# A change to a kernel

A Trainium2 kernel in raw Bass. Each change is traced through the code before it is run; then its result is given, and at the end why.

## The inputs

The reference program's inputs, by name, type and shape:

~~~text
x: float32 [4, 512, 512]
ctx_2048: float32 [4, 512, 512]
L0_ffn_attn_norm_w: float32 [512]
L0_ffn_q_w: float32 [2048, 512]
L0_ffn_k_w: float32 [512, 512]
L0_ffn_v_w: float32 [512, 512]
L0_ffn_o_w: float32 [512, 2048]
L0_ffn_q_norm_w: float32 [128]
L0_ffn_k_norm_w: float32 [128]
L0_ffn_ffn_norm_w: float32 [512]
L0_ffn_gate_w: float32 [8, 512]
L0_ffn_wg: float32 [8, 352, 512]
L0_ffn_wu: float32 [8, 352, 512]
L0_ffn_wd: float32 [8, 512, 352]
~~~

## The kernel

This version passes the check below. Parts that the changes do not touch are left out, as marked.

~~~python
import concourse.bass as bass
from concourse import mybir
from contextlib import ExitStack
F32 = mybir.dt.float32
F32R = mybir.dt.float32r
BF16 = mybir.dt.bfloat16
U32 = mybir.dt.uint32
I32 = mybir.dt.int32
ALU = mybir.AluOpType
ACT = mybir.ActivationFunctionType
AX = mybir.AxisListType
B, S, D = 4, 512, 512
P = 128
NT = B * S // P
TT = S // P
KC = D // P
HD = 128
HQ, HKV = 16, 4
G = HQ // HKV
# ... lines 20 to 24 left out
RSQRT_MAGIC = float(0x5F3759DF)
# ... lines 26 to 39 left out
    def chain(self, ins):
        self.done(ins)
        self.wait()
# ... lines 43 to 138 left out
RING_E = 2
# ... lines 140 to 143 left out
RING_W = 3
# ... lines 145 to 174 left out
def mixer(nc, x, ctxT, w_attn, wqkvo, wexp, wx_dram, qn, kn, cos, sin, w_ffn, gate_d, ident_d, mask_d, dispf_d, ident, logits, wcolf, extra, last_acc,
          x2_saved, hid_added, f_in, shifted, exped, weighed, extra_saved, row_dram, out):
    with ExitStack() as ctx:
        def sb(name, shape, dt=F32):
            return ctx.enter_context(nc.sbuf_tensor(name, shape, dt))
        def sem(name):
            return ctx.enter_context(nc.semaphore(name))
        NCH, QKV = 10, 6
        R = G * HD + HD
# ... lines 184 to 192 left out
        r2, hms = sb("r2", [P, NT]), sb("hms", [P, NT])
        acc = [last_acc] + [sb(f"acc{i}", [P, TT, D]) for i in range(1, RING_X)]
        w = [sb(f"w_{n}", [P, NCH, CH], F32R) for n in ("hi", "lo")]
# ... lines 196 to 198 left out
        hT = [sb(f"hT_{n}", [P, KC, S], F32R) for n in ("hi", "lo")]
        rot = [sb(f"rot{i}", [P, R]) for i in range(2)]
        r = sb("r", [P, TT, R])
        qT = [sb(f"qT_{n}", [P, G, S], F32R) for n in ("hi", "lo")]
        kT = [[sb(f"kT{i}_{n}", [P, S], F32R) for n in ("hi", "lo")] for i in range(2)]
# ... lines 204 to 206 left out
        aT = [sb(f"aT_{n}", [P, RING_A, S], F32R) for n in ("hi", "lo")]
        ssum, rn = sb("ssum", [P, TT, G + 1]), sb("rn", [P, TT, G + 1])
        n1, n2, n15 = (sb(n, [P, TT * (G + 1)]) for n in ("n1", "n2", "n15"))
        nscale = [sb(f"nscale{i}", [P, TT, G]) for i in range(2)]
        bias, total, rtotal = sb("bias", [P, G * TT]), sb("total", [P, G * TT]), sb("rtotal", [P, G * TT])
        NB = KC * TT
        cb = sb("cb", [P, KC, S])
        camax, camaxall, cinv, cscale = (sb(n, [P, NB]) for n in ("camax", "camaxall", "cinv", "cscale"))
# ... lines 215 to 231 left out
        bank = [ctx.enter_context(nc.psum_tensor(f"bank{i}", [P, S], F32)) for i in range(8)]
        AUX, SC, PT, PV = 2, 3, 5, 7
        TR = (PT, PT + 1, AUX, PT, AUX)
        FIRST_T, FIRST_P = (PT, PT + 1, AUX, PV), (0, 1, SC, SC + 1)
        const_in, table_in, table_step = sem("const_in"), sem("table_in"), sem("table_step")
        stage_in = [sem(f"stage_in{i}") for i in range(RING_W)]
        wq_in, wkv_in, wo_in = ([sem(f"{n}{i}") for i in range(2)] for n in ("wq_in", "wkv_in", "wo_in"))
        q_saved, kv_saved, o_saved = ([sem(f"{n}{i}") for i in range(2)] for n in ("q_saved", "kv_saved", "o_saved"))
        ehi_saved, elo_saved = [sem(f"ehi_saved{i}") for i in range(RING_E)], [sem(f"elo_saved{i}") for i in range(RING_W)]
# ... lines 241 to 244 left out
        q_rotated, kv_rotated, rope_added, k_ready = sem("q_rotated"), sem("kv_rotated"), sem("rope_added"), sem("k_ready")
        qk_tr, qk_hi, qk_lo = sem("qk_tr"), sem("qk_hi"), sem("qk_lo")
        scored, biased, exp_done, inverted = sem("scored"), sem("biased"), sem("exp_done"), sem("inverted")
        prob_ready, prob3_ready, norm_seed, norm_done, pool_own = (sem(n) for n in ("prob_ready", "prob3_ready", "norm_seed", "norm_done", "pool_own"))
# ... lines 249 to 252 left out
        camax_done, callmax_done, cinv_ready, cv_ready, cr_ready, cd_ready = (sem(n) for n in (
            "camax_done", "callmax_done", "cinv_ready", "cv_ready", "cr_ready", "cd_ready"))
        norm1_ready, xhat_ready, ainv_ready, xv_ready, xr_ready, xd_ready = (sem(n) for n in (
            "norm1_ready", "xhat_ready", "ainv_ready", "xv_ready", "xr_ready", "xd_ready"))
        xt_done, xT_ready, xp_done, x1_ready, norm2_ready, r2_ready = (sem(n) for n in (
# ... lines 258 to 287 left out
        def _(sp):
# ... lines 289 to 296 left out
            def load_ctx(f):
                if f:
                    sp.wait_ge(xp_done, TT * f)
                for k in range(KC):
                    sp.dma_start(cb[:, k, :], ctxT[f, k * P:(k + 1) * P, :]).then_inc(c_in[k], 16)
            def load_raw(n):
                kind, j, c = RAW[n]
                if n >= RING_W:
                    old, oj, oc = RAW[n - RING_W]
                    if old == "q":
                        sp.wait_ge(wqkv_lo, QKV * oj + oc + 1)
                    else:
                        sp.wait_ge(wo_lo, G * oj + oc + 1)
                sp.dma_start(stage[n % RING_W], wqkvo[j, c if kind == "q" else QKV + c, :, :]).then_inc(stage_in[n % RING_W], 16)
            def load_exp(m):
                n = NRAW + m
                if m < RING_W:
                    sp.wait_ge(wo_lo, NIT - RING_W + m + 1)
                else:
                    sp.wait_ge(elo_saved[n % RING_W], 16 * ((m - RING_W) // RING_W + 1))
                e, (at, cols, _) = m // len(PIECES), PIECES[m % len(PIECES)]
                sp.dma_start(stage[n % RING_W][:, 0:cols], wexp[e, :, at:at + cols]).then_inc(stage_in[n % RING_W], 16)
            def save_exp(m):
# ... lines 320 to 323 left out
                sp.dma_start(wx_dram[e, 1, :, at:at + cols], stage[(NRAW + m) % RING_W][:, 0:cols]).then_inc(elo_saved[(NRAW + m) % RING_W], 16)
            def save_split(g, lo, hi, saved):
                for i in range(2):
                    sp.dma_start(ws_dram[g, i, :, lo * CH:hi * CH], (wqkv(g, i) if hi <= QKV else w[i])[:, lo:hi, :].rearrange("p c n -> p (c n)").bitcast(F32)).then_inc(saved[i], 16)
            def load_split(g, lo, hi, saved, landed):
                for i in range(2):
                    sp.wait_ge(saved[i], 16 * HKV if lo >= QKV else 16 * (HKV - 1))
                    if g == 0 and hi <= QKV:
                        sp.wait_ge(first_saved[i], 32)
                    sp.dma_start(w[i][:, lo:hi, :].rearrange("p c n -> p (c n)").bitcast(F32), ws_dram[g, i, :, lo * CH:hi * CH]).then_inc(landed[i], 16)
# ... lines 334 to 336 left out
            def load_kv(j):
                sp.wait_ge(projkv, TT * j)
                load_split(j % HKV, KC, QKV, kv_saved, wkv_in)
            def load_o(j):
                sp.wait_ge(o_done, TT * j)
                load_split(j % HKV, QKV, NCH, o_saved, wo_in)
            def save_qkv(j):
                sp.wait_ge(wqkv_lo, QKV * (j + 1))
                save_split(j, 0, KC, q_saved if j else first_saved)
                save_split(j, KC, QKV, kv_saved if j else first_saved)
            def save_o(j):
                sp.wait_ge(wo_lo, G * (j + 1))
                save_split(j, QKV, NCH, o_saved)
# ... lines 350 to 356 left out
            load_x(0)
            load_ctx(0)
            for n in range(RING_W):
                load_raw(n)
            for dst, src in ((mask_sb[:, :], mask_d), (wcolf[:, :], w_ffn), (gate[:, :, :], gate_d)):
# ... lines 362 to 369 stand in the diff
            save_qkv(0)
            for it in range(NIT):
                b, g = divmod(it, HKV)
                if it + 1 < HKV:
                    save_qkv(it + 1)
                if g == 0 and 1 <= b and b + 1 < B:
                    load_x(b + 1)
                if it == 0:
                    for n in range(12, 18):
                        load_raw(n)
                if it == 1:
                    for n in range(18, 25):
                        load_raw(n)
                    save_o(0)
                    for n in range(25, 28):
                        load_raw(n)
                if 2 <= it <= HKV:
                    for n in range(28 + G * (it - 2), 28 + G * (it - 1)):
                        load_raw(n)
                if g == HKV - 1 and b:
                    save_x2(b - 1)
                for h in range(G):
                    for place in range(1, 4):
                        for kind, m in units(it, h, place):
                            if kind == "ew":
                                save_exp(m)
                                if m + RING_W < NPIECE:
# ... lines 397 to 409 left out
                if it == NIT - 2:
                    sp.wait_ge(xp_done, NT)
                    sp.dma_start(cb[:, 3, 0:NF * E], dispf_d[:, E * NT:E * NT + NF * E]).then_inc(f_in, 16)
# ... lines 413 to 422 left out
            for i in range(RING_W):
                sp.wait_ge(elo_saved[i], 16 * ((NPIECE - (i - NRAW) % RING_W + RING_W - 1) // RING_W))
        @block.gpsimd
        def _(pool):
# ... lines 427 to 433 left out
            def add_rope(j, t):
                if j == 0:
                    pool.wait_ge(kv_rotated, t + 1)
                    nc.gpsimd.tensor_tensor(r[:, t, G * HD:R], r[:, t, G * HD:R], rot[t % 2][:, G * HD:R], ALU.add).then_inc(rope_added, 1)
                    return
                pool.wait_ge(kv_rotated, TT * j + t + 1)
                nc.gpsimd.tensor_tensor(r[:, t, :], r[:, t, :], rot[t % 2][:, :], ALU.add).then_inc(rope_added, 1)
            def add_first(t):
                pool.wait_ge(q_rotated, t + 1)
                nc.gpsimd.tensor_tensor(r[:, t, 0:G * HD], r[:, t, 0:G * HD], rot[t % 2][:, 0:G * HD], ALU.add).then_inc(first_added, 1)
            def newton(j):
                own = Steps(pool, pool_own, 1 + NEWTON_STEPS * (j - 1))
                y, half = rn[:, :, :].rearrange("p t h -> p (t h)"), ssum[:, :, :].rearrange("p t h -> p (t h)")
                pool.wait_ge(norm_seed, j + 1)
                for i in range(3):
                    own.chain(nc.gpsimd.tensor_tensor(n1[:, :], y, y, ALU.mult))
                    own.chain(nc.gpsimd.tensor_tensor(n2[:, :], n1[:, :], half, ALU.mult))
                    own.chain(nc.gpsimd.tensor_tensor(n1[:, :], n15[:, :], n2[:, :], ALU.subtract))
                    if i < 2:
                        own.chain(nc.gpsimd.tensor_tensor(y, y, n1[:, :], ALU.mult))
                nc.gpsimd.tensor_tensor(y, y, n1[:, :], ALU.mult).then_inc(norm_done, 1)
                assert own.n == NEWTON_STEPS
            def normalise(it, h, q):
                pool.wait_ge(inverted, 16 * it + 4 * h + q + 1)
                p = prob[(G * it + h) % (LAG + 1)][:, P_AT[q]:P_AT[q] + KEYS[q]]
                nc.gpsimd.tensor_tensor(p, p, rtotal[:, 4 * h + q:4 * h + q + 1].broadcast_to([P, KEYS[q]]), ALU.mult).then_inc(prob_ready, 1)
            def tables():
                pool.wait_ge(table_in, 16 * 3)
                pool.wait_ge(const_in, 16 * 6)
                pool.wait_ge(cr_ready, KC)
# ... lines 464 to 466 left out
                for n in "qk":
                    nc.gpsimd.tensor_tensor(wneg[n], zero, hrow[n][:, H:HD], ALU.subtract).then_inc(table_step, 1)
                pool.wait_ge(table_step, 3)
                c3, s3 = cos_sb.rearrange("p (t h) -> p t h", h=H), sin_sb.rearrange("p (t h) -> p t h", h=H)
                for n in "qk":
                    for a in range(2):
                        sl = slice(a * H, (a + 1) * H)
                        other = hrow[n][:, 0:H] if a else wneg[n]
# ... lines 475 to 485 stand in the diff
                if g == 1 and b:
                    add_hidden(b - 1)
                for h in range(G):
                    normalise(it, h, 0)
                    normalise(it, h, 1)
# ... lines 491 to 499 left out
        def _(pe):
            def transposes_x(f, t, after=None):
                n = TT * f + t
                pe.wait_ge(xd_ready, n + 1)
                if f and t in (0, 3):
                    pe.wait_ge(qk_lo, (G + 1) * (HKV * (f - 1) + (2 if t == 0 else 3)))
                if f and t:
                    pe.wait_ge(x1_ready, n)
                for k in range(KC):
                    last = nc.tensor.transpose(tr_bank(f, t)[:, k * P:(k + 1) * P], (xw[t % 2] if f else first_rows[t])[:, k * P:(k + 1) * P], ident[:, :])
                last.then_inc(xt_done, 1)
            def product_x(f, t):
                n = TT * f + t
                pe.wait_ge(xT_ready, n + 1)
                pe.wait_ge(cd_ready, KC * (f + 1))
                for k in range(KC):
                    last = nc.tensor.matmul(bank[AUX][:, :], xT[:, k, :], cb[:, k, :], start=(k == 0), stop=(k == KC - 1))
                last.then_inc(xp_done, 1)
            def first_maxima():
                pe.wait_ge(camax_done, KC)
# ... lines 520 to 534 stand in the diff
                pe.wait_ge(x1_ready, TT * (f + 1))
                if f and t:
                    pe.wait_ge(hlo_ready, n)
                for k in range(KC):
                    last = nc.tensor.transpose(tr_bank(f, t)[:, k * P:(k + 1) * P], acc[f % RING_X][:, t, k * P:(k + 1) * P], ident[:, :])
                last.then_inc(ht_done, 1)
            def transposes_r(rb, t):
# ... lines 542 to 546 left out
                for k in range(KC):
                    last = nc.tensor.transpose(bank[AUX][:, k * P:(k + 1) * P], acc[rb % RING_X][:, t, k * P:(k + 1) * P], ident[:, :])
                last.then_inc(rt_done, 1)
            def last_transposes(t):
# ... lines 551 to 554 left out
                for k in range(KC):
                    last = nc.tensor.transpose(bank[AUX + t][:, k * P:(k + 1) * P], acc[(B - 1) % RING_X][:, t, k * P:(k + 1) * P], ident[:, :])
                last.then_inc(rt_done, 1)
            def last_route(t):
# ... lines 559 to 561 left out
                for k in range(KC):
                    last = nc.tensor.matmul(bank[PV][:, t * E:(t + 1) * E], r[:, t, k * P:(k + 1) * P], gate[:, k, :], start=(k == 0), stop=(k == KC - 1))
                last.then_inc(rl_done, 1)
            def route(rb, t):
                pe.wait_ge(tok_ready, TT * rb + t + 1)
                pe.wait_ge(gate_ready, 1)
                for k in range(KC):
                    last = nc.tensor.matmul(bank[AUX][:, 0:E], xT[:, k, :], gate[:, k, :], start=(k == 0), stop=(k == KC - 1))
                last.then_inc(rl_done, 1)
            def project(j, t, kv):
                b = j // HKV
                if j == 0:
                    pe.wait_ge(hlo_ready, t + 1)
                elif t == 0 and not kv:
                    pe.wait_ge(hlo_ready, TT * (b + 1))
                if t == 0 and j < HKV:
                    pe.wait_ge(wqkv_lo, QKV * j + (QKV if kv else KC))
                elif t == 0:
                    for i in range(2):
                        pe.wait_ge(wkv_in[i] if kv else wq_in[i], 16 * (j - HKV + 1))
# ... lines 582 to 588 stand in the diff
                    for n, (a, c) in enumerate(SPLITS):
                        last = nc.tensor.matmul(o, hT[a][:, k, t * P:(t + 1) * P], wkv(j, c, k) if kv else wq(j, c, k),
                                                start=(k == 0 and n == 0), stop=(k == KC - 1 and n == 2))
                last.then_inc(projkv if kv else projq, 1)
            def transpose_qk(j, i):
                it = j - 1
                if i == 1 and j == 0:
                    pe.wait_ge(first_added, TT)
                if i == 0:
                    pe.wait_ge(k_ready, j + 1)
                    need(pe, pt_copied, 16 * it + 4 * (G - LAG))
                if i == 2 and j:
                    b, g = divmod(it, HKV)
                    if g == 1 and b + 1 < B:
                        pe.wait_ge(x1_ready, TT * (b + 1) + 3)
                    if g == 2 and b + 1 < B:
                        pe.wait_ge(hlo_ready, TT * (b + 2))
                    if g == HKV - 1 and b:
                        pe.wait_ge(lg_ready, TT * b)
                if i >= 2:
                    need(pe, qk_lo, (G + 1) * j + {2: 0, 3: 1, 4: 3}[i])
                at = G * HD if i == 0 else (i - 1) * HD
                for t in range(TT):
                    last = nc.tensor.transpose(bank[TR[i]][:, t * P:(t + 1) * P], r[:, t, at:at + HD], ident[:, :])
                last.then_inc(qk_tr, 1)
# ... lines 614 to 630 left out
            def values(s, j):
# ... lines 632 to 637 left out
                nc.tensor.matmul(bank[PV][:, j * P:S], v[it % (LAG + 1)][:, j, :], pT[:, PT_AT[j]:PT_AT[j] + QS[j]],
                                 start=(j == 0), stop=(j == TT - 1)).then_inc(pv_step, 1)
            def output(o, t):
# ... lines 641 to 650 left out
                need(pe, o_added, TT * o + t - 1)
                for h in range(G):
                    for n, (a, c) in enumerate(SPLITS):
                        last = nc.tensor.matmul(bank[t % 2][:, :], aT[a][:, (G * o + h) % RING_A, t * P:(t + 1) * P], wo(c, h),
                                                start=(h == 0 and n == 0), stop=(h == G - 1 and n == 2))
# ... lines 656 to 671 stand in the diff
                work = {"q": lambda t: project(it + 1, t, False), "kv": lambda t: project(it + 1, t, True), "o": lambda t: output(it - 1, t),
                        "t": lambda i: transpose_qk(it + 1, i), "u": lambda i: transpose_qk(it, i),
                        "xt": lambda t: transposes_x(b + 1, t), "xp": lambda t: product_x(b + 1, t), "ht": lambda t: transposes_h(b + 1, t),
                        "rt": lambda t: transposes_r(b - 1, t), "rl": lambda t: route(b - 1, t)}
                def fill(h, place):
# ... lines 677 to 720 left out
        def _(act):
# ... lines 722 to 736 left out
            def dequantise_rows(f, t):
                act.wait_ge(xr_ready, TT * f + t + 1)
                row, back = (xw[t % 2], ascale[t % 2]) if f else (first_rows[t], ascale_all[:, t, :])
                for k in range(KC):
                    sl = slice(k * P, (k + 1) * P)
                    last = nc.scalar.activation(row[:, sl], row[:, sl], ACT.Copy, scale=back[:, k:k + 1])
                last.then_inc(xd_ready, 1)
            def copy_xT(f, t):
                n = TT * f + t
                act.wait_ge(xt_done, n + 1)
                if f:
                    act.wait_ge(xp_done, n)
                need(act, rl_done, TT * (f - 2))
                nc.scalar.activation(xT[:, :, :].rearrange("p k n -> p (k n)") if f else r[:, t, 0:D], tr_bank(f, t)[:, :], ACT.Copy).then_inc(xT_ready, 1)
            def scale_ctx(f, k):
                act.wait_ge(cinv_ready, f + 1)
                for n in range(TT):
                    sl = slice(n * P, (n + 1) * P)
                    last = nc.scalar.activation(cb[:, k, sl], cb[:, k, sl], ACT.Copy, scale=cinv[:, k * TT + n:k * TT + n + 1])
                last.then_inc(cv_ready, 1)
            def dequantise_ctx(f, k):
                act.wait_ge(cr_ready, KC * f + k + 1)
                for n in range(TT):
                    sl = slice(n * P, (n + 1) * P)
                    last = nc.scalar.activation(cb[:, k, sl], cb[:, k, sl], ACT.Copy, scale=cscale[:, k * TT + n:k * TT + n + 1])
                last.then_inc(cd_ready, 1)
# ... lines 763 to 770 left out
            def hi_qkv(j, c):
                n = RAW.index(("q", j, c))
                act.wait_ge(stage_in[n % RING_W], 16 * (n // RING_W + 1))
                if j >= 2:
                    act.wait_ge(projq if c < KC else projkv, TT * j)
                    act.wait_ge(q_saved[0] if c < KC else kv_saved[0], 16 * (j - 1))
                for sl, scale_w in pieces(c):
                    last = nc.scalar.activation(wqkv(j, 0)[:, c, sl], stage[n % RING_W][:, sl], ACT.Copy, scale=scale_w)
                last.then_inc(wqkv_hi, 1)
            def hi_o(j, c):
                n = RAW.index(("o", j, c))
                act.wait_ge(stage_in[n % RING_W], 16 * (n // RING_W + 1))
                need(act, o_done, TT * j)
                need(act, o_saved[0], 16 * j)
                nc.scalar.activation(w[0][:, QKV + c, :], stage[n % RING_W], ACT.Copy).then_inc(wo_hi, 1)
            def hi_exp(m):
                n, (_, cols, k) = NRAW + m, PIECES[m % len(PIECES)]
                act.wait_ge(stage_in[n % RING_W], 16 * (n // RING_W + 1))
# ... lines 789 to 804 left out
            def last_copy(t):
                act.wait_ge(rt_done, NT - TT + t + 1)
                act.wait_ge(qk_tr, (G + 1) * NIT)
                nc.scalar.activation(r[:, t, 0:D], bank[AUX + t][:, :], ACT.Copy).then_inc(tok_ready, 1)
            def copy_tok(rb, t):
# ... lines 810 to 812 left out
                nc.scalar.activation(xT[:, :, :], bank[AUX][:, :].rearrange("p (k n) -> p k n", n=P), ACT.Copy).then_inc(tok_ready, 1)
            def square_q(j, t):
                act.wait_ge(projq, TT * j + t + 1)
                if j:
                    act.wait_ge(rope_added, TT * j + t - 1)
# ... lines 818 to 823 left out
            def square_kv(j, t):
                b = j // HKV
                act.wait_ge(projkv, TT * j + t + 1)
                if t == 0:
                    act.wait_ge(r2_ready, b + 1)
                if j == 0:
                    need(act, rope_added, t - 1)
                nc.scalar.activation(v[j % (LAG + 1)][:, t, :], kv_bank(j, t)[:, HD:2 * HD], ACT.Copy, scale=r2[:, b * TT + t:b * TT + t + 1])
                nc.scalar.activation(rot[t % 2][:, G * HD:R], kv_bank(j, t)[:, 0:HD], ACT.Square, accum_out=ssum[:, t, G:G + 1]).then_inc(kv_squared, 1)
# ... lines 833 to 837 left out
            def copy_p(s, j):
                act.wait_ge(pt_tr, 4 * s + j + 1)
                need(act, pv_step, 4 * s + j - 3)
                nc.scalar.activation(pT[:, PT_AT[j]:PT_AT[j] + QS[j]], bank[PT + j % 2][:, 0:QS[j]], ACT.Copy).then_inc(pt_copied, 1)
            def hi_attn(s):
# ... lines 843 to 847 left out
                nc.scalar.activation(aT[0][:, s % RING_A, :], bank[PV][:, :], ACT.Copy).then_inc(at_hi, 1)
            def hi_qk(j, i):
                act.wait_ge(qk_tr, (G + 1) * j + i + 1)
                o = kT[j % 2][0][:, :] if i == 0 else qT[0][:, i - 1, :]
                nc.scalar.activation(o, bank[TR[i]][:, :], ACT.Copy).then_inc(qk_hi, 1)
            for dst, src in ((ident[:, :], ident_d), (wcol[:, :], w_attn), (cos_sb, cos), (sin_sb, sin),
                             (hrow["q"], qn.rearrange("(a d) -> a d", a=1).broadcast_to([P, HD])),
                             (hrow["k"], kn.rearrange("(a d) -> a d", a=1).broadcast_to([P, HD]))):
                act.dma_start(dst, src).then_inc(const_in, 16)
            for t in range(TT):
# ... lines 858 to 893 stand in the diff
                work = {"q": lambda t: square_q(it + 1, t), "kv": lambda t: square_kv(it + 1, t),
                        "t": lambda i: hi_qk(it + 1, i), "u": lambda i: hi_qk(it, i),
                        "xh": lambda t: normalised(b + 1, t), "xv": lambda t: scale_rows(b + 1, t), "xd": lambda t: dequantise_rows(b + 1, t),
                        "xt": lambda t: copy_xT(b + 1, t), "cv": lambda k: scale_ctx(b + 1, k), "cd": lambda k: dequantise_ctx(b + 1, k),
                        "yh": lambda t: hidden(b + 1, t), "ht": lambda t: hi_h(b + 1, t),
                        "rs": lambda t: square_rows(b - 1, t), "rt": lambda t: copy_tok(b - 1, t),
                        "wq": lambda c: hi_qkv(it + 2, c), "wo": lambda c: hi_o(it - 1, c), "ew": hi_exp}
# ... lines 901 to 937 left out
        def _(dve):
# ... lines 939 to 967 left out
            def first_ctx_maxima(k):
                dve.wait_ge(c_in[k], 16)
                nc.vector.tensor_reduce(camax[:, k * TT:(k + 1) * TT], cb[:, k, :].rearrange("p (n d) -> p n d", d=P), AX.X, ALU.max,
                                        apply_absolute_value=True).then_inc(camax_done, 1)
            def first_spread():
                dve.wait_ge(cm_turned, 1)
                nc.vector.tensor_reduce(cmx[:, :], bank[PV][0:NB, 0:P], AX.X, ALU.max).then_inc(cm_row, 1)
                dve.wait_ge(cm_row, 1)
                nc.vector.tensor_copy(cmb[:, :], cmx[:, :].broadcast_to([NB, P])).then_inc(cm_spread, 1)
            def round_fp8(z):
                own.chain(nc.vector.tensor_scalar(xm[:, :].bitcast(U32), z.bitcast(U32), EXPONENT_BITS, None, ALU.bitwise_and))
                own.chain(nc.vector.tensor_scalar(xm[:, :], xm[:, :], FP8_LEAST_NORMAL, None, ALU.max))
                own.chain(nc.vector.scalar_tensor_tensor(z, xm[:, :], FP8_ROUND, z, ALU.mult, ALU.add))
                return nc.vector.scalar_tensor_tensor(z, xm[:, :], FP8_ROUND, z, ALU.mult, ALU.subtract)
            def round_rows(f, t):
                n = TT * f + t
                dve.wait_ge(xv_ready, n + 1)
                need(dve, xr_ready, n)
                if f:
                    dve.wait_ge(cr_ready, KC * (f + 1))
                round_fp8(xw[t % 2][:, :] if f else first_rows[t]).then_inc(xr_ready, 1)
            def ctx_maxima(f):
                for k in range(KC):
                    dve.wait_ge(c_in[k], 16 * (f + 1))
                nc.vector.tensor_reduce(camax[:, :], cb[:, :, :].rearrange("p c (n k) -> p (c n) k", k=P), AX.X, ALU.max,
                                        apply_absolute_value=True).then_inc(camax_done, KC)
            def ctx_scales(f):
                if f:
                    dve.wait_ge(callmax_done, f)
                    dve.wait_ge(cd_ready, KC * f)
                else:
                    dve.wait_ge(cm_back, 1)
                own.chain(nc.vector.tensor_scalar(camax[:, :], camaxall[:, :] if f else bank[PV][:, P:P + NB], 1e-6, None, ALU.max))
                own.chain(nc.vector.reciprocal(cinv[:, :], camax[:, :]))
                own.chain(nc.vector.tensor_scalar(cscale[:, :], camax[:, :], -1.0 / FP8_MAX, None, ALU.mult))
                nc.vector.tensor_scalar(cinv[:, :], cinv[:, :], FP8_MAX, None, ALU.mult).then_inc(cinv_ready, 1)
            def round_ctx(f, k):
                n = KC * f + k
                dve.wait_ge(cv_ready, n + 1)
                need(dve, cr_ready, n)
                dve.wait_ge(xr_ready, TT * f if f else TT)
                round_fp8(cb[:, k, :]).then_inc(cr_ready, 1)
            def add_product(f, t):
                n = TT * f + t
                a = acc[f % RING_X][:, t, :]
                dve.wait_ge(xp_done, n + 1)
                nc.vector.tensor_tensor(a, (bank[AUX] if f else bank[FIRST_P[t]])[:, :], a, ALU.add).then_inc(x1_ready, 1)
                dve.wait_ge(x1_ready, n + 1)
                own.done(nc.vector.bn_stats(stats2[:, t, :], a))
# ... lines 1017 to 1028 left out
            def hidden_norm(f):
                rows = slice(f * TT, (f + 1) * TT)
                own.done(nc.vector.tensor_scalar(hms[:, rows], ms[:, :], 0.5e-6, None, ALU.mult))
                rsqrt(nc, own.chain, r2[:, rows], ms[:, :], t1[:, :], t2[:, :])
                dve.sem_inc(r2_ready, 1)
# ... lines 1034 to 1038 left out
            def lo_qkv(j, c):
                n = RAW.index(("q", j, c))
                dve.wait_ge(wqkv_hi, QKV * j + c + 1)
                if j >= 2:
                    dve.wait_ge(q_saved[1] if c < KC else kv_saved[1], 16 * (j - 1))
                for sl, scale_w in pieces(c):
                    last = nc.vector.scalar_tensor_tensor(wqkv(j, 1)[:, c, sl], stage[n % RING_W][:, sl], scale_w, wqkv(j, 0)[:, c, sl].bitcast(F32),
                                                          ALU.mult, ALU.subtract)
                last.then_inc(wqkv_lo, 1)
# ... lines 1048 to 1053 left out
            def lo_exp(m):
                n, (_, cols, k) = NRAW + m, PIECES[m % len(PIECES)]
                dve.wait_ge(exp_hi, m + 1)
                o, i, hi = raw[n % RING_W][:, 0:cols], stage[n % RING_W][:, 0:cols], ehi[m % RING_E][:, 0:cols].bitcast(F32)
                if k is None:
                    nc.vector.tensor_tensor(o, i, hi, ALU.subtract).then_inc(exp_lo, 1)
                else:
                    nc.vector.scalar_tensor_tensor(o, i, wcolf[:, k:k + 1], hi, ALU.mult, ALU.subtract).then_inc(exp_lo, 1)
            def route_norm(rb):
# ... lines 1063 to 1066 left out
                dve.sem_inc(rms_ready, 1)
            def keep_logits(rb, t):
                n = TT * rb + t
                dve.wait_ge(rl_done, n + 1)
                nc.vector.tensor_scalar(logits[:, n, :], bank[AUX][:, 0:E], extra[:, n, 0:1], None, ALU.mult).then_inc(lg_ready, 1)
            def rotate(j, t, kv):
                n, at, heads, name = (kv_bank(j, t)[:, 0:HD], G * HD, 1, "k") if kv else (q_bank(j, t)[:, :], 0, G, "q")
                src = n.rearrange("p (h d) -> p h d", h=heads)
                if kv:
                    dve.wait_ge(kv_squared, TT * j + t + 1)
                    if j == 0:
                        need(dve, rope_added, t - 1)
                else:
                    dve.wait_ge(q_squared, TT * j + t + 1)
                    if j:
                        dve.wait_ge(rope_added, TT * j + t - 1)
# ... lines 1083 to 1086 left out
                o = r[:, t, at:at + heads * HD].rearrange("p (h d) -> p h d", h=heads)
                o2 = rot[t % 2][:, at:at + heads * HD].rearrange("p (h d) -> p h d", h=heads)
                c, s = tab[name, "c"][:, t, :], tab[name, "s"][:, t, :]
                nc.vector.tensor_tensor(o, src, c.unsqueeze(1).broadcast_to([P, heads, HD]), ALU.mult)
                nc.vector.tensor_tensor(o2[:, :, 0:H], src[:, :, H:HD], s[:, 0:H].unsqueeze(1).broadcast_to([P, heads, H]), ALU.mult)
                last = nc.vector.tensor_tensor(o2[:, :, H:HD], src[:, :, 0:H], s[:, H:HD].unsqueeze(1).broadcast_to([P, heads, H]), ALU.mult)
                last.then_inc(kv_rotated if kv else q_rotated, 1)
            def rest_kv(j, t):
                rotate(j, t, True)
            def start_norms(j):
                b = j // HKV
                flat, u = ssum[:, :, :].rearrange("p t h -> p (t h)"), n1[:, :]
                own.chain(nc.vector.scalar_tensor_tensor(ssum[:, :, :], ssum[:, :, :], 0.5 / HD,
                                                         hms[:, b * TT:(b + 1) * TT].unsqueeze(2).broadcast_to([P, TT, G + 1]), ALU.mult, ALU.add))
# ... lines 1101 to 1113 stand in the diff
                dve.wait_ge(rope_added, TT * (j + 1))
                k = r[:, :, G * HD:R]
                nc.vector.tensor_tensor(k, k, rn[:, :, G:G + 1].broadcast_to([P, TT, HD]), ALU.mult).then_inc(k_ready, 1)
                own.chain(nc.vector.tensor_scalar(nscale[j % 2][:, :, :], rn[:, :, 0:G], -HD ** -0.5, None, ALU.mult))
            def maxima(it, h, q):
                n = 4 * h + q
                dve.wait_ge(scored, 16 * it + n + 1)
                nc.vector.tensor_scalar(prob[(G * it + h) % (LAG + 1)][:, P_AT[q]:P_AT[q] + KEYS[q]], bank[SC + q % 2][:, 0:KEYS[q]], nscale[it % 2][:, q, h:h + 1], None,
# ... lines 1122 to 1130 left out
            def lo_attn(s):
# ... lines 1132 to 1134 left out
                nc.vector.tensor_tensor(aT[1][:, s % RING_A, :], bank[PV][:, :], aT[0][:, s % RING_A, :].bitcast(F32), ALU.subtract).then_inc(at_lo, 1)
            def lo_qk(j, i):
                dve.wait_ge(qk_hi, (G + 1) * j + i + 1)
                hi, lo = (kT[j % 2][0][:, :], kT[j % 2][1][:, :]) if i == 0 else (qT[0][:, i - 1, :], qT[1][:, i - 1, :])
                nc.vector.tensor_tensor(lo, bank[TR[i]][:, :], hi.bitcast(F32), ALU.subtract).then_inc(qk_lo, 1)
            def add_output(o, t):
                dve.wait_ge(o_done, TT * o + t + 1)
                a = acc[o // HKV % RING_X][:, t, :]
                nc.vector.tensor_tensor(a, bank[t % 2][:, :], a, ALU.add).then_inc(o_added, 1)
# ... lines 1144 to 1147 left out
            for t in range(TT):
                first_row_maxima(t)
                if t + 1 < TT:
                    first_ctx_maxima(t + 1)
            own.wait()
# ... lines 1153 to 1186 stand in the diff
            for it in range(NIT):
                b, g = divmod(it, HKV)
                work = {"q": lambda t: rotate(it + 1, t, False), "kv": lambda t: rest_kv(it + 1, t), "o": lambda t: add_output(it - 1, t),
                        "t": lambda i: lo_qk(it + 1, i), "u": lambda i: lo_qk(it, i),
                        "n": lambda _: start_norms(it + 1), "m": lambda _: apply_norms(it + 1),
                        "xb": lambda t: rows_stats(b + 1, t), "xn": lambda _: rows_norm(b + 1), "xa": lambda t: row_scales(b + 1, t),
                        "xr": lambda t: round_rows(b + 1, t), "cm": lambda _: ctx_maxima(b + 1), "cs": lambda _: ctx_scales(b + 1),
                        "cr": lambda k: round_ctx(b + 1, k), "xp": lambda t: add_product(b + 1, t), "yn": lambda _: sum_norm(b + 1),
                        "yr": lambda _: hidden_norm(b + 1), "ht": lambda t: lo_h(b + 1, t),
                        "rn": lambda _: route_norm(b - 1), "rl": lambda t: keep_logits(b - 1, t),
                        "wq": lambda c: lo_qkv(it + 2, c), "wo": lambda c: lo_o(it - 1, c), "ew": lo_exp}
# ... lines 1198 to 1216 left out
            def part_shift():
                dve.wait_ge(xp_done, NT)
# ... lines 1219 to 1251 left out
            nc.vector.tensor_tensor(logits[:, NT - TT:NT, :], bank[PV][:, 0:TT * E].rearrange("p (t e) -> p t e", e=E),
                                    rms[:, NT - TT:NT].unsqueeze(2).broadcast_to([P, TT, E]), ALU.mult).then_inc(lg_ready, TT)
# ... lines 1254 to 1262 left out
def moe(nc, dispf_d, disph_d, load_expert, we, gu_in, dn_in, ident, logits, idg, ids, first, second, eoff, eneed, ecum, extra, xg, x_in, last_acc,
        x2_saved, hid_added, f_in, shifted, exped, weighed, extra_saved, row_dram, out):
    with ExitStack() as ctx:
        def sb(name, shape, dt=F32):
            return ctx.enter_context(nc.sbuf_tensor(name, shape, dt))
        def sem(name):
            return ctx.enter_context(nc.semaphore(name))
        half, ws = [sb(f"half{i}", [P, 1]) for i in range(2)], [sb(f"ws{i}", [P, 1]) for i in range(2)]
        xT = [[sb(f"xT{i}_{n}", [P, KC, P], F32R) for i in range(2)] for n in ("hi", "lo")]
        sg = [sb(f"sg{i}", [P, I]) for i in range(2)]
        h = [sb(f"hh{i}", [P, IP]) for i in range(2)]
        hT = [[sb(f"hT2_{i}_{n}", [P, IC, P], F32R) for i in range(2)] for n in ("hi", "lo")]
# ... lines 1275 to 1281 left out
        xtr_done, xT_ready, up_done, silu_done, h_ready = (sem(n) for n in ("xtr_done", "xT_ready", "eup_done", "esilu_done", "h_ready"))
# ... lines 1283 to 1285 left out
        JT = 2 * NT
# ... lines 1287 to 1295 left out
        sl, hi = sb("sl", [P, JT]), sb("hi", [P, JT])
# ... lines 1297 to 1318 left out
        def _(sp):
            def landed(e, down):
                sp.wait_ge((dn_in if down else gu_in)[e % RING_WE], 32 * (e // RING_WE + 1))
                sp.sem_inc(dn_ready if down else gu_ready, 1)
# ... lines 1323 to 1330 left out
            sp.sem_inc(up_done, 1)
            sp.sem_inc(down_done, 1)
# ... lines 1333 to 1351 left out
        def _(pool):
# ... lines 1353 to 1368 left out
            def other_rows(i):
# ... lines 1370 to 1374 left out
                pool.sem_inc(out_free, 1)
# ... lines 1376 to 1385 left out
        def _(pe):
            def transposes(i):
                pe.wait_ge(x_in[i % NG], 16 * (i // NG + 1))
                if i:
                    pe.wait_ge(xT_ready, i)
# ... lines 1391 to 1393 left out
            def up(i, at):
                pe.wait_ge(xT_ready, i + 1)
# ... lines 1396 to 1449 left out
        def _(act):
# ... lines 1451 to 1469 left out
            nc.scalar.activation(iotas[:, :, :], iotab.unsqueeze(2).broadcast_to([P, P, JT]), ACT.Copy).then_inc(spread, 1)
# ... lines 1471 to 1486 left out
        def _(dve):
# ... lines 1488 to 1498 left out
            def lo_x(i):
# ... lines 1500 to 1502 left out
                nc.vector.tensor_tensor(xT[1][i % 2][:, :, :], xtr[:, :].rearrange("p (k n) -> p k n", n=P), xT[0][i % 2][:, :, :].bitcast(F32),
                                        ALU.subtract).then_inc(xT_ready, 1)
            def slot_weight(i):
                if i >= 2:
                    dve.wait_ge(ws_ready, i - 1)
                nc.vector.tensor_scalar(half[i % 2][:, :], xg[i % NG][:, W2:W2 + 1], second[:, i:i + 1], None, ALU.mult).then_inc(half_ready, 1)
# ... lines 1509 to 1511 left out
                nc.vector.scalar_tensor_tensor(ws[i % 2][:, :], xg[i % NG][:, W1:W1 + 1], first[:, i:i + 1], half[i % 2][:, :], ALU.mult, ALU.add).then_inc(ws_ready, 1)
# ... lines 1513 to 1559 left out
            for c in range(2):
                some = slice(c * NT, (c + 1) * NT)
                V.tensor_tensor(oh[:, :, some], iotas[:, :, some], lob[:, some].unsqueeze(1).broadcast_to([P, P, NT]), ALU.is_equal).then_inc(onehots, 1)
# ... lines 1563 to 1602 left out
def kernel(x, ctx_2048, L0_ffn_attn_norm_w, L0_ffn_q_w, L0_ffn_k_w, L0_ffn_v_w, L0_ffn_o_w, L0_ffn_q_norm_w, L0_ffn_k_norm_w,
# ... lines 1604 to 1614 left out
    kv = np.concatenate([kT, vT], axis=2).reshape(HKV, 2, 2, P, 2 * HD)
# ... lines 1616 to 1651 left out
~~~

## The check

Each version is built for the chip and then run in the instruction-level simulator with its race detector on. The run must end, and the outputs must be finite and agree with the reference within bounds. A version can fail by a data race, a semaphore race, a deadlock, NaN or inf, wrong values, a read of memory that it has not written, or a refusal by the build. The simulator fills memory that was never written with NaN and refuses most reads of bytes that still belong to an earlier tile.

## Change 1, to the kernel above

~~~diff
--- before.py
+++ after.py
@@ -362,8 +362,10 @@
                 sp.dma_start(dst, src).then_inc(table_in, 16)
             for n in range(RING_W, QKV):
                 load_raw(n)
+            for n in range(QKV, QKV + RING_W):
+                load_raw(n)
             save_x1(0)
-            for n in range(QKV, 2 * QKV):
+            for n in range(QKV + RING_W, 2 * QKV):
                 load_raw(n)
             load_x(1)
             load_ctx(1)
@@ -475,11 +477,15 @@
                         nc.gpsimd.tensor_tensor(tab[n, "c"][:, :, sl], c3, hrow[n][:, sl].unsqueeze(1).broadcast_to([P, TT, H]), ALU.mult).then_inc(table_step, 1)
                         nc.gpsimd.tensor_tensor(tab[n, "s"][:, :, sl], s3, other.unsqueeze(1).broadcast_to([P, TT, H]), ALU.mult).then_inc(table_step, 1)
             nc.gpsimd.memset(n15[:, :], 1.5).then_inc(pool_own, 1)
+            pool.wait_ge(cinv_ready, 1)
+            for k in range(KC):
+                blocks = cb[:, k, :].rearrange("p (n d) -> p n d", d=P)
+                nc.gpsimd.tensor_tensor(blocks, blocks, cinv[:, k * TT:(k + 1) * TT].unsqueeze(2).broadcast_to([P, TT, P]), ALU.mult).then_inc(cv_ready, 1)
             tables()
             for t in range(TT):
+                add_rope(0, t)
+            for t in range(TT):
                 add_first(t)
-            for t in range(TT):
-                add_rope(0, t)
             for it in range(NIT):
                 b, g = divmod(it, HKV)
                 work = {"kv": lambda t: add_rope(it + 1, t), "n": lambda _: newton(it + 1), "cm": lambda _: column_maxima(b + 1)}
@@ -520,15 +526,13 @@
                 nc.tensor.transpose(bank[PV][0:NB, 0:P], camax[:, :], ident[:, :]).then_inc(cm_turned, 1)
                 pe.wait_ge(cm_spread, 1)
                 nc.tensor.transpose(bank[PV][:, P:P + NB], cmb[:, :], ident[0:NB, 0:NB]).then_inc(cm_back, 1)
-            def first_products():
-                for k in range(KC):
-                    pe.wait_ge(cd_ready, k + 1)
-                    for t in range(TT):
-                        if k == 0:
-                            pe.wait_ge(xT_ready, t + 1)
-                        last = nc.tensor.matmul(bank[FIRST_P[t]][:, :], r[:, t, k * P:(k + 1) * P], cb[:, k, :], start=(k == 0), stop=(k == KC - 1))
-                        if k == KC - 1:
-                            last.then_inc(xp_done, 1)
+            def first_product(k, t):
+                pe.wait_ge(cd_ready, k + 1)
+                if k == 0:
+                    pe.wait_ge(xT_ready, t + 1)
+                last = nc.tensor.matmul(bank[FIRST_P[t]][:, :], r[:, t, k * P:(k + 1) * P], cb[:, k, :], start=(k == 0), stop=(k == KC - 1))
+                if k == KC - 1:
+                    last.then_inc(xp_done, 1)
             def transposes_h(f, t):
                 n = TT * f + t
                 pe.wait_ge(acc_ready, n + 1)
@@ -582,7 +586,7 @@
                 need(pe, kv_rotated if kv else q_rotated, TT * j + t if j else t - 1)
                 if t == 0:
                     need(pe, o_added, TT * (j - 2))
-                if j == 0 and not kv:
+                if j == 0 and kv:
                     pe.wait_ge(x1_ready, TT)
                 o = kv_bank(j, t)[:, 0:2 * HD] if kv else q_bank(j, t)[:, :]
                 for k in range(KC):
@@ -656,16 +660,26 @@
                 last.then_inc(o_done, 1)
             pe.wait_ge(const_in, 16 * 6)
             first_maxima()
-            for t in range(TT):
-                transposes_x(0, t)
-            first_products()
+            transposes_x(0, 0)
+            transposes_x(0, 1)
+            first_product(0, 0)
+            first_product(0, 1)
+            transposes_x(0, 2)
+            first_product(0, 2)
+            transposes_x(0, 3)
+            first_product(0, 3)
+            for k in range(1, KC):
+                for t in range(TT):
+                    first_product(k, t)
             for t in range(TT):
                 transposes_h(0, t)
             for t in range(TT):
+                project(0, t, True)
+            for t in range(TT - 1):
                 project(0, t, False)
-            for t in range(TT):
-                project(0, t, True)
-            for i in range(G):
+            transpose_qk(0, 0)
+            project(0, TT - 1, False)
+            for i in range(1, G):
                 transpose_qk(0, i)
             for it in range(NIT):
                 b, g = divmod(it, HKV)
@@ -858,36 +872,38 @@
                 normalised(0, t)
             for t in range(TT):
                 scale_rows(0, t)
-            for t in range(TT):
-                scale_ctx(0, t)
-                dequantise_rows(0, t)
-                if t:
-                    copy_xT(0, t - 1)
-            copy_xT(0, TT - 1)
+            dequantise_rows(0, 0)
+            dequantise_rows(0, 1)
+            copy_xT(0, 0)
+            dequantise_ctx(0, 0)
+            copy_xT(0, 1)
+            dequantise_rows(0, 2)
+            copy_xT(0, 2)
+            dequantise_rows(0, 3)
             act.wait_ge(const_in, 16 * 6)
             nc.scalar.activation(identb[:, :], ident[:, :], ACT.Copy)
-            dequantise_ctx(0, 0)
+            copy_xT(0, 3)
+            dequantise_ctx(0, 1)
             hi_qkv(0, 0)
-            dequantise_ctx(0, 1)
+            dequantise_ctx(0, 2)
             hi_qkv(0, 1)
-            dequantise_ctx(0, 2)
             hi_qkv(0, 2)
             dequantise_ctx(0, 3)
-            hi_qkv(0, 3)
+            for c in range(3, QKV):
+                hi_qkv(0, c)
             for t in range(TT):
                 hidden(0, t)
             for t in range(TT):
                 hi_h(0, t)
-            hi_qkv(0, 4)
-            hi_qkv(0, 5)
+            for t in range(TT):
+                square_kv(0, t)
             for t in range(TT):
                 square_q(0, t)
                 hi_qkv(1, t)
-            for t in range(TT):
-                square_kv(0, t)
+            hi_qk(0, 0)
             hi_qkv(1, 4)
             hi_qkv(1, 5)
-            for i in range(G):
+            for i in range(1, G):
                 hi_qk(0, i)
             for it in range(NIT):
                 b, g = divmod(it, HKV)
@@ -1101,13 +1117,24 @@
                 own.chain(nc.vector.tensor_scalar(u.bitcast(U32), flat.bitcast(U32), 1, None, ALU.logical_shift_right))
                 nc.vector.tensor_scalar(rn[:, :, :].rearrange("p t h -> p (t h)").bitcast(I32), u.bitcast(I32), -1.0,
                                         RSQRT_MAGIC - 2.0 ** 22, ALU.mult, ALU.add).then_inc(norm_seed, 1)
-            def first_norms():
-                y, half = rn[:, :, :].rearrange("p t h -> p (t h)"), ssum[:, :, :].rearrange("p t h -> p (t h)")
-                dve.wait_ge(norm_seed, 1)
+            def first_norms(lo, hi):
+                shape = [P, TT, hi - lo]
+                half, y = ssum[:, :, lo:hi], rn[:, :, lo:hi]
+                m1, m2 = (n[:, 0:TT * (hi - lo)].rearrange("p (t h) -> p t h", t=TT) for n in (n1, n2))
+                own.chain(nc.vector.scalar_tensor_tensor(half, half, 0.5 / HD, hms[:, 0:TT].unsqueeze(2).broadcast_to(shape), ALU.mult, ALU.add))
+                own.chain(nc.vector.tensor_scalar(m1.bitcast(U32), half.bitcast(U32), 1, None, ALU.logical_shift_right))
+                own.chain(nc.vector.tensor_scalar(y.bitcast(I32), m1.bitcast(I32), -1.0, RSQRT_MAGIC - 2.0 ** 22, ALU.mult, ALU.add))
                 for i in range(3):
-                    own.chain(nc.vector.tensor_tensor(n1[:, :], y, y, ALU.mult))
-                    own.chain(nc.vector.scalar_tensor_tensor(n2[:, :], n1[:, :], -1.0, half, ALU.mult, ALU.mult))
-                    own.chain(nc.vector.scalar_tensor_tensor(y, n2[:, :], 1.5, y, ALU.add, ALU.mult))
+                    own.chain(nc.vector.tensor_tensor(m1, y, y, ALU.mult))
+                    own.chain(nc.vector.scalar_tensor_tensor(m2, m1, -1.0, half, ALU.mult, ALU.mult))
+                    own.chain(nc.vector.scalar_tensor_tensor(y, m2, 1.5, y, ALU.add, ALU.mult))
+            def first_keys():
+                dve.wait_ge(rope_added, TT)
+                k = r[:, :, G * HD:R]
+                nc.vector.tensor_tensor(k, k, rn[:, :, G:G + 1].broadcast_to([P, TT, HD]), ALU.mult).then_inc(k_ready, 1)
+            def first_scale():
+                own.chain(nc.vector.tensor_scalar(nscale[0][:, :, :], rn[:, :, 0:G], -HD ** -0.5, None, ALU.mult))
+                dve.sem_inc(norm_seed, 1)
                 dve.sem_inc(norm_done, 1)
             def apply_norms(j):
                 dve.wait_ge(norm_done, j + 1)
@@ -1153,34 +1180,36 @@
             first_scales()
             first_spread()
             ctx_scales(0)
-            for t in range(TT):
-                round_rows(0, t)
-            for k in range(KC):
+            round_rows(0, 0)
+            round_rows(0, 1)
+            round_ctx(0, 0)
+            round_rows(0, 2)
+            round_rows(0, 3)
+            for k in range(1, KC):
                 round_ctx(0, k)
             dve.wait_ge(const_in, 16 * 6)
-            for c in range(RING_W):
+            for c in range(QKV):
                 lo_qkv(0, c)
             for t in range(TT):
                 add_product(0, t)
             sum_norm(0)
-            lo_qkv(0, 3)
+            hidden_norm(0)
             for t in range(TT):
                 lo_h(0, t)
-            hidden_norm(0)
-            lo_qkv(0, 4)
-            lo_qkv(0, 5)
             dve.wait_ge(table_in, 16 * 3)
             nc.vector.tensor_tensor(gate[:, :, :], gate[:, :, :], wcolf[:, :].unsqueeze(2).broadcast_to([P, KC, E]), ALU.mult).then_inc(gate_ready, 1)
             dve.wait_ge(table_step, 11)
             for t in range(TT):
+                rest_kv(0, t)
+            first_norms(G, G + 1)
+            first_keys()
+            for t in range(TT):
                 rotate(0, t, False)
                 lo_qkv(1, t)
-            for t in range(TT):
-                rest_kv(0, t)
-            start_norms(0)
-            first_norms()
-            apply_norms(0)
-            for i in range(G):
+            first_norms(0, G)
+            first_scale()
+            lo_qk(0, 0)
+            for i in range(1, G):
                 lo_qk(0, i)
             lo_qkv(1, 4)
             lo_qkv(1, 5)
~~~

### Trace

1. Hunks, in order.
- SP: `load_raw` 6..8 (`range(QKV, QKV + RING_W)`) now precede `save_x1(0)`; touches `stage`, `wqkv_lo`.
- Pool: four in-place multiplies of `cb` by `cinv`, incrementing `cv_ready`, before `tables()`; `add_rope` now precedes `add_first`, touching `r`, `rot`, `rope_added`, `first_added`.
- PE: `first_products` becomes `first_product(k, t)`, interleaved with `transposes_x`; banks 0, 1, 3, 4 and 5, 6, 2, 7.
- PE: the `x1_ready` wait moves to the kv projection; kv projections run first, and `transpose_qk(0, 0)` precedes the last q projection.
- ACT: `scale_ctx(0, t)` is removed; `dequantise_rows`, `copy_xT`, `dequantise_ctx`, `hi_qkv`, `square_kv`, `square_q` and `hi_qk` are reordered.
- DVE: `first_norms(lo, hi)`, `first_keys` and `first_scale` are added; these touch `ssum`, `rn`, `n1`, `n2`, `nscale[0]`, `k_ready`, `norm_seed`, `norm_done`.
- DVE: `round_ctx(0, 0)` moves between `round_rows(0, 1)` and `round_rows(0, 2)`; `lo_qkv`, `hidden_norm` and the rope order are changed.

2. SP loads. With `RING_W = 3`, `load_raw(6)` looks at `RAW[3]`, the q kind with j=0, c=3, and waits `wqkv_lo >= 4`; 7 and 8 wait for 5 and 6. Does this cross with `save_x1(0)`? DVE now has `for c in range(QKV): lo_qkv(0, c)` before `add_product`, so all six increments precede `x1_ready` on that queue. Loads 3..5 need `wqkv_lo` 1..3 and come first. The order is consistent, provided DVE reaches `lo_qkv`.

3. Pool scaling. `pool.wait_ge(cinv_ready, 1)` follows the last write of `cinv`, since that instruction carries `.then_inc(cinv_ready, 1)`. Has `cb` landed? DVE waited `c_in[k]` for each k in `first_ctx_maxima`, and the maxima fed the PE through `camax_done`, then `cm_back`, before `ctx_scales(0)`. The reads of `cb` therefore end before Pool writes. Shapes: `blocks` is [128, 4, 128] and `cinv[:, 4k:4k+4]` is broadcast to the same shape. Both operands are in SBUF, so the rule in the Trainium skill's GPSIMD Engine Reference against PSUM is respected. Each core works on its own 16 partitions with no cross-partition read. After four trips `cv_ready` is 4.

4. Does ACT still hold an order to `cscale` without `scale_ctx`'s wait? `dequantise_ctx(0, k)` waits `cr_ready >= k+1`, and `round_ctx` starts only after `cv_ready`, hence after `cinv_ready`. `cscale` was completed by `own.chain` before that. Closed.

5. DVE start-up, by hand. After `ctx_scales(0)`:
- `round_rows(0, 0)`: waits `xv_ready >= 1`; increments `xr_ready` to 1.
- `round_rows(0, 1)`: waits `xv_ready >= 2` and `need(dve, xr_ready, 1)`; increments `xr_ready` to 2.
- `round_ctx(0, 0)`: n = 0. It waits `cv_ready >= 1`, met by Pool. Then comes `dve.wait_ge(xr_ready, TT * f if f else TT)`.
With f = 0 the conditional picks `TT`, and TT = S // P = 512 // 128 = 4. So the wait is `xr_ready >= 4`.

6. Who can raise `xr_ready` from 2 to 4? The printed increment is the one ending `round_fp8(xw[t % 2][:, :] if f else first_rows[t]).then_inc(xr_ready, 1)`, once per call. The calls for t = 2 and t = 3 now stand after `round_ctx(0, 0)` on the same DVE stream. Could a left-out line add increments? The ACT wait `act.wait_ge(xr_ready, TT * f + t + 1)` counts exactly one per row, so a foreign increment would release rows before rounding. The old order issued all four rows first, so the value 4 was already due from DVE itself. The diff has no hunk at `round_ctx`, so the `TT` arm stays.

7. Can the DVE stream pass the wait? The Trainium skill's architecture page gives each engine its own instruction stream, and the PSUM page calls the VectorE queue strict FIFO. `round_rows(0, 2)` is behind the wait and cannot be issued. DVE stays there with `xr_ready` at 2.

8. Consequences on the others. ACT does `dequantise_rows(0, 0)` and `(0, 1)` on values 1 and 2, then `copy_xT(0, 0)` after the PE transpose, then `dequantise_ctx(0, 0)`, which waits `cr_ready >= 1`; only the blocked `round_ctx` can give it. PE, after `transposes_x(0, 0)` and `(0, 1)`, stops in `first_product(0, 0)` on `cd_ready >= 1`. Pool finishes its four multiplies and stops in `tables()` on `cr_ready >= KC`. SP stops at `load_raw(3)` on `wqkv_lo >= 1`. None of these increments `xr_ready`.

9. Is a race met before that point? PE's `transposes_x(0, 0)` and `(0, 1)` write banks 5 and 6; the early DVE traffic printed is in bank 7 (`bank[PV]`). Bank 7 is rewritten by `transposes_x(0, 3)`, which needs `xd_ready >= 4` and is not reached. Pool's `cb` accesses are ordered as in step 3. The ACT writes into `r[:, t, 0:D]` precede any Pool use of `r`. Some start-up lines are left out, but the diff does not alter them.

10. Remaining places, briefly. `first_norms(G, G + 1)` has `m1` as `n1[:, 0:4]` in shape [128, 4, 1]; `first_norms(0, G)` takes 16 of the 20 columns. `ssum[..., G]` is written by `square_kv`, whose `kv_squared` DVE waits for in `rotate`; columns 0..3 come through `q_squared`. `n15` is untouched. `first_scale` raises `norm_seed` and `norm_done` to 1, so `newton(1)`'s wait of 2 and `apply_norms(1)`'s wait of 2 keep their counts. `k_ready` becomes 1 in `first_keys`, after `rope_added >= 4` from `add_rope(0, t)`, which Pool now issues before `add_first`. The crossing of `transpose_qk(0, 0)` with q projection 3 uses bank 5 against a q bank and shows no cycle. None of this is reached.

11. Weighing. The certain fault is `round_ctx(0, 0)` waiting for four row increments, two of which are issued behind it by the same engine. It holds on every schedule and comes early in start-up, with no earlier race or bad read found. The forecast is a hang: DVE waits for itself and ACT, PE, Pool and SP wait behind it.

Verdict before the run: it deadlocks (chance of passing: 2 in 100).

### Result

The version deadlocked.

~~~text
DeadlockException: Deadlock detected!
simulate(): machine quiescent with 33 timeline(s) still parked — deadlock:
  core 0 I-1033: parked on SemWait { wait: SyncWait { sync_type: semaphore, id: 176, ant_name: Some("cr_ready"), wait_mode: sem_ge_imm, wait_value: Some(4), wait_reg: None }, receive_overhead_ns: 35 }
  core 0 I-11841: parked on SemWait { wait: SyncWait { sync_type: semaphore, id: 182, ant_name: Some("xr_ready"), wait_mode: sem_ge_imm, wait_value: Some(4), wait_reg: None }, receive_overhead_ns: 7 }
[cut]
~~~

## Trying a fix

Steps 5 to 7 found it: parked I-11841 is `round_ctx(0, 0)` waiting `xr_ready` >= 4, with 2 reached; I-1033, `cr_ready` >= 4, is Pool's `tables()`. The message is cut. A repair needs count 2 at k = 0 and `cr_ready` before row 2 reuses `xm`.

~~~diff
--- before.py
+++ after.py
@@ -1002,4 +1002,6 @@
                 if f:
                     dve.wait_ge(cr_ready, KC * (f + 1))
+                elif t >= 2:
+                    dve.wait_ge(cr_ready, 1)
                 round_fp8(xw[t % 2][:, :] if f else first_rows[t]).then_inc(xr_ready, 1)
             def ctx_maxima(f):
@@ -1022,5 +1024,5 @@
                 dve.wait_ge(cv_ready, n + 1)
                 need(dve, cr_ready, n)
-                dve.wait_ge(xr_ready, TT * f if f else TT)
+                dve.wait_ge(xr_ready, TT * f if f else (TT if k else 2))
                 round_fp8(cb[:, k, :]).then_inc(cr_ready, 1)
             def add_product(f, t):
~~~

At k = 0 both counted row increments are already issued, and rows 2 and 3 wait for the one context increment issued before them, so DVE drains and `xm` is handed over safely both ways. Later values of k still wait for 4. The main risk is a second fault behind the hang: `kv_bank` and the aliased buffers are in left-out lines, and the kv projections now start after fewer `hlo_ready` counts. The printed queues show no further cycle. Chance of passing: 77 in 100.

The patched version passed the check.

The pass confirms that the start-up no longer hangs and that nothing later fails this check; the patched version was not run on a chip. The patch cures the fault and keeps the whole change. Its `elif t >= 2:` also makes row 3 wait, which adds nothing after row 2's wait. It gives up only overlap of row 2 with `round_ctx(0, 0)`. No run tested that hunk alone. Naming `tables()` was an inference.

## Why change 1 failed

The rule that decides the case is that of step 7, applied to the counts in the code: an engine's stream cannot pass its own wait for an increment issued behind it. In the passing kernel the order protected the wait, since all four rows preceded any `round_ctx`. The Trainium skill's page on hangs names unsatisfiable semaphore waits as a cause, so a chip would hang as well; not run.

The trace in hindsight. The forecast was right. Steps 5 to 7 decided it, and they hold.

One risk was missed. Steps 9 and 10 survey the rest but never follow the scratch `xm` from `round_ctx(0, 0)` into `round_rows(0, 2)`, where the failing version had no wait on `cr_ready`. `round_fp8` ends in an unchained read of `xm`, which row 2's waits on `xv_ready` and `xr_ready` do not cover. The patched version adds the wait; no run shows that race.

Step 2 rests on the left-out `RAW`, step 9 on the left-out `tr_bank` and step 10 on the left-out `q_bank`. The first result settles the hang and agrees with step 8 on `tables()`. The patched version's pass bears on the later reordering in step 10: this check finds no fault in it.

To carry over. When calls on one engine are interleaved in a new order, recount every fixed wait value inside the moved helpers against the increments issued before them, and check that scratch shared between the helpers, here `xm`, is still guarded in the new order.
